# A change to a kernel

A Trainium2 kernel in raw Bass. Each change is traced through the code before it is run; then its result is given, and at the end why.

## The inputs

From the reference program:

~~~python
kernel_name = 'mk_sandwich_d1_jaxref_r4_856e08'
~~~

The reference program's inputs, by name, type and shape:

~~~text
L0_attn_hidden_states: float32 [4, 1024, 512]
L0_attn_W_in: float32 [512, 2048]
L0_attn_b_in: float32 [2048]
L0_attn_conv_w: float32 [4, 1024]
L0_attn_conv_b: float32 [1024]
L0_attn_W_x: float32 [1024, 160]
L0_attn_W_dt: float32 [128, 1024]
L0_attn_b_dt: float32 [1024]
L0_attn_W_out: float32 [1024, 512]
L0_attn_b_out: float32 [512]
L0_attn_a_log: float32 [1024, 16]
L0_attn_d_param: float32 [1024]
L0_ffn_SU_ug: float32 [512]
L0_ffn_SU_dp: float32 [2048]
L0_ffn_Wscale_ug: float32 [4096]
L0_ffn_Wscale_dp: float32 [512]
L0_ffn_W_up: float32 [2048, 512]
L0_ffn_W_gate: float32 [2048, 512]
L0_ffn_W_down: float32 [512, 2048]
~~~

## The kernel

This version passes the check below. Parts that the changes do not touch are left out, as marked.

~~~python
import concourse.bass as bass
from concourse import mybir
from contextlib import ExitStack
F32 = mybir.dt.float32
F32R = mybir.dt.float32r
ALU = mybir.AluOpType
ACT = mybir.ActivationFunctionType
P = 128
DM, DI, NST, DTR, KC = 512, 1024, 16, 128, 4
FF = 2048
BATCH, SEQ = 4, 1024
TOK = BATCH * SEQ
EPS = 1e-5
BIG = 3.0e38
T = 256
TB = T // P
NCH = TOK // T
CPB = SEQ // T
KT = DM // P
DT = DI // P
HALO = KC - 1
def wait_first(eng, sem, value, passed):
    eng.wait_ge(sem, value)
    eng.sem_inc(passed, 1)
def mamba_block(nc, x, W, scratch_bc, x2):
    ctx = ExitStack()
    with ctx:
# ... lines 28 to 31 left out
        def sem(name):
            return ctx.enter_context(nc.semaphore(name))
# ... lines 34 to 64 left out
        conv = [sb(f"conv{i}", [P, DT, T]) for i in range(2)]
        delta = [sb(f"delta{i}", [P, DT, T]) for i in range(2)]
# ... lines 67 to 71 left out
        NBG = 2
        NG = NST // NBG
        bb = [sb(f"bb{i}", [P, NBG, T]) for i in range(2)]
        dbx = [sb(f"dbx{i}", [P, DT, T]) for i in range(2)]
        h = [sb(f"h{i}", [P, DT, T]) for i in range(2)]
        da = sb("da", [P, DT, T])
        carry = sb("carry", [P, NST, DT])
        da0 = sb("da0", [P, NST, DT])
# ... lines 80 to 88 left out
        m_filled = sem("m_filled"); m_evac = sem("m_evac")
        conv_done = sem("conv_done"); gate_done = sem("gate_done")
        bc_stored = sem("bc_stored")
# ... lines 92 to 98 stand in the diff
        rstd2_done = sem("rstd2_done"); shift2_done = sem("shift2_done"); res_done = sem("res_done")
        z_done = sem("z_done")
        NLOAD = 13
        sp_passed, pe_passed, dve_passed, pool_passed = (sem(f"{e}_passed") for e in ("sp", "pe", "dve", "pool"))
# ... lines 103 to 105 left out
        O_XT, O_HID, O_CONV = 0, KT, KT + DT
# ... lines 107 to 111 left out
        def unit(c, i):
            if isinstance(c, int) and c < 0:
                return i
# ... lines 115 to 129 stand in the diff
            iteration(0, 0, False, True)
# ... lines 131 to 134 left out
        def run(eng, iteration, front0, epilogue):
            pair, finish = schedule(iteration, front0, epilogue)
            with eng.Fori(0, (NCH - 2) // 2) as p:
                pair(p)
            finish()
        @block.sync
        def _(sp):
# ... lines 142 to 152 left out
            def b_rows(c, g):
                sp.dma_start(bb[g % 2][:, :, :],
                             scratch_bc[bass.ds(c, 1), NBG * g:NBG * (g + 1), :].broadcast_to([P, NBG, T])
                             ).then_inc(bb_in[g % 2], 16)
# ... lines 157 to 161 left out
            def first_rows(c1, g, first):
                if g == 0:
                    wait_first(sp, bc_stored, 16 * TB * (c1 + 1), sp_passed)
                if not first:
                    wait_first(sp, dbx_done, (c1 - 1) * NST + NST - NBG + NBG * g, sp_passed)
                b_rows(c1, g)
# ... lines 168 to 171 left out
            def iteration(c, par, has_back, has_front):
                if has_front:
                    if isinstance(c, int) and c == 0:
                        wait_first(sp, m_filled, KT, sp_passed)
# ... lines 176 to 199 stand in the diff
                wait_first(sp, z_done, TB * NCH, sp_passed)
                sp.dma_start(x2[NCH - 1, :, :].rearrange("(a p) m -> p a m", p=P), xb[:, :, :]).then_inc(x2_stored, 16)
                wait_first(sp, x2_stored, 16 * NCH, sp_passed)
            run(sp, iteration, front0, epilogue)
        @block.tensor
        def _(pe):
# ... lines 206 to 219 left out
            def in_proj(c, i, column, src):
                take(i, unit(c, i))
                for kt in range(KT):
                    mm = pe.matmul(pM[:, slot_of(i), :], w_in[:, kt, column:column + P], src[:, kt, :],
                                   start=(kt == 0), stop=(kt == KT - 1))
                mm.then_inc(m_filled, 1)
            def hidden(c, dt, par):
                if dt == 0:
# ... lines 228 to 235 stand in the diff
                                   start=(k == 0), stop=(k == KC - 1))
                mm.then_inc(m_filled, 1)
            def x_proj(c, par):
                pe.wait_ge(conv_done, c + 2)
                take(O_DTIN, unit(c, O_DTIN))
                for dt in range(DT):
# ... lines 242 to 259 stand in the diff
                              start=True, stop=True).then_inc(m_filled, 1)
            def gates(c, dt, par, has_front):
                n = gate_unit(c, dt, has_front)
                take(dt, n)
                for kt in range(KT):
                    mm = pe.matmul(pM[:, slot_of(dt), :], w_in[:, kt, DI + dt * P:DI + (dt + 1) * P], xnT[par][:, kt, :],
                                   start=(kt == 0), stop=(kt == KT - 1))
                mm.then_inc(m_filled, 1)
# ... lines 268 to 277 left out
            def turn_y(c):
# ... lines 279 to 287 left out
            def out_proj(c, steps):
# ... lines 289 to 296 left out
            def iteration(c, par, has_back, has_front):
                for n in range(NST):
                    if n:
                        turn_h(c, n - 1)
# ... lines 301 to 325 stand in the diff
            def front0():
                pe.wait_ge(loaded, 16 * NLOAD)
                for kt in range(KT):
                    xT(-1, kt, 1)
                for dt in range(DT):
                    hidden(-1, dt, 1)
                pe.wait_ge(setup_d, DT * KC)
# ... lines 333 to 342 stand in the diff
            run(pe, iteration, front0, epilogue)
        @block.scalar
        def _(act):
# ... lines 346 to 357 left out
            def conv_out(c, dt, par):
                if dt == 0 and not (isinstance(c, int) and c < 1):
                    act.wait_ge(y_gated, c)
                full(O_CONV + dt, unit(c, O_CONV + dt))
                act.activation(conv[1 - par][:, dt, :], pM[:, (O_CONV + dt) % 4, :], ACT.Identity,
                               bias=b_conv[:, dt:dt + 1]).then_inc(m_evac, 1)
            def conv_silu(c, par):
                act.wait_ge(m_evac, unit(c, O_CONV + DT - 1) + 1)
                act.activation(conv[1 - par][:, :, :], conv[1 - par][:, :, :], ACT.Silu).then_inc(conv_done, 1)
            def x_proj(c, par):
                full(O_DTIN, unit(c, O_DTIN))
                if not (isinstance(c, int) and c < 0):
                    act.wait_ge(delta_done, c + 1)
                act.activation(dtin[:, :], pM[:, O_DTIN % 4, :], ACT.Copy).then_inc(m_evac, 1)
# ... lines 372 to 389 stand in the diff
                act.wait_ge(q_done, c + 2)
                act.activation(soft_w[:, :, :], soft_w[:, :, :], ACT.Ln).then_inc(ln_done, 1)
            def first_decay(c):
                act.wait_ge(da0_raw, c + 2)
                act.activation(da0[:, :, :], da0[:, :, :], ACT.Exp).then_inc(da0_done, 1)
            def exps(c, n, par, hf):
# ... lines 396 to 402 left out
            def gates(c, dt, has_front):
                if dt == 0 and not (isinstance(c, int) and c == 0):
                    act.wait_ge(out_mm, TB * c)
                full(dt, gate_unit(c, dt, has_front))
                act.activation(gate[:, dt, :], pM[:, dt % 4, :], ACT.Identity,
                               bias=b_in[:, DT + dt:DT + dt + 1]).then_inc(m_evac, 1)
            def late_gates(c, has_front, which):
                for dt in which:
                    gates(c, dt, has_front)
                if which and which[-1] == DT - 1:
                    act.wait_ge(m_evac, gate_unit(c, DT - 1, has_front) + 1)
# ... lines 414 to 446 stand in the diff
                xT(-1, 1)
                for dt in range(DT):
                    hidden(-1, dt, 1)
                for dt in range(DT):
# ... lines 451 to 463 stand in the diff
            def norm_stats(c):
# ... lines 465 to 470 left out
            def norm(c):
                dve.wait_ge(rstd_done, c + 2)
                for tb in range(TB):
                    dve.tensor_scalar(xb[:, tb, :], xb[:, tb, :], mv[:, tb, 0:1], rstd[:, tb:tb + 1],
                                      ALU.subtract, ALU.mult).then_inc(xn_done, 1)
            def halo(c):
# ... lines 477 to 487 left out
            def soft_end(c, par):
                dve.wait_ge(ln_done, c + 2)
                dve.tensor_tensor(soft_w[:, :, :], soft_w[:, :, :], soft_e, ALU.subtract).then_inc(lq_done, 1)
                dve.wait_ge(lq_done, c + 2)
# ... lines 492 to 498 stand in the diff
                for hf in range(2):
# ... lines 500 to 505 stand in the diff
                dve.wait_ge(scan_done, c * (NST * 2) + 2 * (n + 1))
                if not (isinstance(c, int) and c == 0):
                    dve.wait_ge(dbx_done, c * NST + n + 1)
                dve.tensor_scalar(carry[:, n, :], h[n % 2][:, :, T - 1], lim_now[:, 1:2], lim_now[:, 0:1],
                                  ALU.min, ALU.max).then_inc(carry_done, 1)
            def add_h(c, n, par):
# ... lines 512 to 530 left out
            def out_stats(c, tb):
                dve.wait_ge(out_mm, TB * (c - 1) + tb + 1)
                dve.bn_stats(stats2[:, tb, :], pX[:, tb, :]).then_inc(st2_done, 1)
                wait_first(dve, st2_done, TB * (c - 1) + tb + 1, dve_passed)
                dve.bn_aggr(mv2[:, tb, :], stats2[:, tb, :]).then_inc(mv2_done, 1)
            def out_norm(c):
# ... lines 537 to 541 left out
                for tb in range(TB):
                    dve.wait_ge(shift2_done, TB * (c - 1) + tb + 1)
                    dve.tensor_scalar(xb[:, tb, :], xb[:, tb, :], shift2[:, tb:tb + 1], None, ALU.add).then_inc(res_done, 1)
                for tb in range(TB):
                    dve.wait_ge(res_done, TB * (c - 1) + tb + 1)
                    dve.scalar_tensor_tensor(xb[:, tb, :], pX[:, tb, :], rstd2[:, tb:tb + 1], xb[:, tb, :],
# ... lines 548 to 571 stand in the diff
                    if has_front and n == 13:
                        soft_end(c, par)
            def front0():
                dve.wait_ge(setup_p, 7 + NCH // CPB + 1)
# ... lines 576 to 595 left out
        def _(pool):
            def rsqrt(c, which):
                m, ve, r, sm, sv, sr = ((mv, veps, rstd, mv_done, veps_done, rstd_done),
                                        (mv2, veps2, rstd2, mv2_done, veps2_done, rstd2_done))[which]
                wait_first(pool, sm, TB * (c + 1), pool_passed)
# ... lines 601 to 626 stand in the diff
                                   delta[1 - par][:, :, 0:1].rearrange("p d a -> p a d").broadcast_to([P, NST, DT]),
                                   ALU.mult).then_inc(da0_raw, 1)
            def one_plus_e(c):
# ... lines 630 to 659 stand in the diff
                for t in bcT:
# ... lines 661 to 665 left out
                for c in range(0, NCH + 1, CPB):
# ... lines 667 to 674 stand in the diff
            run(pool, iteration, front0, epilogue)
# ... lines 676 to 678 left out
NCH2 = TOK // T2
HALVES = 2
FH = FF // HALVES
FT = FH // P
def hadamard_block(nc, W, scratch_w):
    ctx = ExitStack()
    with ctx:
        def sb(name, shape, dt=F32):
            return ctx.enter_context(nc.sbuf_tensor(name, shape, dt))
        def sem(name):
            return ctx.enter_context(nc.semaphore(name))
# ... lines 690 to 713 left out
        before = [sum(len(s) for _, s in JOBS[:j]) for j in range(len(JOBS) + 1)]
# ... lines 715 to 788 left out
        def _(act):
# ... lines 790 to 797 left out
def ffn_block(nc, x2, W, scratch_w, scratch_part, out):
    ctx = ExitStack()
    with ctx:
# ... lines 801 to 804 left out
        def sem(name):
            return ctx.enter_context(nc.semaphore(name))
        wug = [sb(f"wug_{s}", [P, KT, 2 * FH], F32R) for s in ("hi", "lo")]
        wd = [sb(f"wd_{s}", [P, FT, DM], F32R) for s in ("hi", "lo")]
        stage = [sb(f"stage{i}", [P, FH]) for i in range(2)]
# ... lines 810 to 827 left out
        w_hi = sem("w_hi"); w_lo = sem("w_lo")
# ... lines 829 to 831 left out
        gate_mm = sem("gate_mm"); up_mm = sem("up_mm"); silu_done = sem("silu_done"); p_done = sem("p_done")
        p_hi = sem("p_hi"); p_lo = sem("p_lo")
        down_mm = sem("down_mm"); o_evac = sem("o_evac"); part_stored = sem("part_stored")
# ... lines 835 to 859 stand in the diff
            sp.dma_start(ident[:, :], W["ident"]).then_inc(small_in, 16)
            sp.dma_start(scale_ug[:, :], W["Wscale_ug"]).then_inc(small_in, 16)
            def load_xs(chunk, step_no):
                if not (isinstance(step_no, int) and step_no == 0):
                    wait_first(sp, xT_filled, KT * step_no, sp_passed)
                sp.dma_start(xs[:, :, :], x2[bass.ds(chunk, 1), :, :].rearrange("c (a p) m -> p (c a) m", p=P)).then_inc(xs_in, 16)
# ... lines 866 to 872 stand in the diff
                    sp.dma_start(rows(scratch_part), part[:, :, :]).then_inc(part_stored, 16)
                else:
                    if not (isinstance(ck, int) and ck == 0):
                        wait_first(sp, o_normed, TB2 * ck, sp_passed)
                        wait_first(sp, out_stored, 16 * ck, sp_passed)
                    sp.dma_start(part[:, :, :], rows(scratch_part)).then_inc(part_in, 16)
# ... lines 879 to 900 stand in the diff
                pool.tensor_scalar(ve[:, :, 0], m[:, :, 1], EPS, 1.0, ALU.add, ALU.mult).then_inc(v_sem, 1)
                pool.wait_ge(v_sem, count)
# ... lines 903 to 914 stand in the diff
            def front(step_no):
                pe.wait_ge(xn_done, TB2 * (step_no + 1))
                for kt in range(KT):
# ... lines 918 to 923 left out
            def step(half_no, ck, base, more):
                i = ck + base
                pe.wait_ge(x_lo, KT * (i + 1))
                for ft in range(FT):
# ... lines 928 to 933 stand in the diff
                                mm = pe.matmul(bank[ft % 2][:, :], wug[a][:, kt, lo:lo + P], xT[b][:, kt, :],
                                               start=(kt == 0 and n == 0), stop=(kt == KT - 1 and n == len(PASSES) - 1))
                        mm.then_inc(filled, 1)
# ... lines 937 to 942 stand in the diff
                    elif tb >= 2:
                        pe.wait_ge(o_evac, TB2 * i + tb - 1)
                    for ft in range(FT):
                        for n, (a, b) in enumerate(PASSES):
# ... lines 947 to 965 stand in the diff
                    act.activation(xT[0][:, kt, :], pT[kt % 2][:, :], ACT.Copy).then_inc(x_hi, 1)
            def step(half_no, ck, base, more):
# ... lines 968 to 973 stand in the diff
                    act.activation(s_gate[ft % 2][:, :], pg[ft % 2][:, :], ACT.Silu,
                                   scale=scale_ug[:, HT + f:HT + f + 1]).then_inc(silu_done, 1)
                    act.wait_ge(p_done, FT * i + ft + 1)
# ... lines 977 to 982 stand in the diff
                    for tb in range(TB2):
                        act.wait_ge(down_mm, TB2 * i + tb + 1)
# ... lines 985 to 999 stand in the diff
                    dve.bn_stats(stats[:, tb, :], xs[:, tb, :]).then_inc(st_done, 1)
                for tb in range(TB2):
                    wait_first(dve, st_done, TB2 * step_no + tb + 1, dve_passed)
                    dve.bn_aggr(mv[:, tb, :], stats[:, tb, :]).then_inc(mv_done, 1)
            def norm(step_no):
                dve.wait_ge(rstd_done, step_no + 1)
                for tb in range(TB2):
                    dve.tensor_scalar(xs[:, tb, :], xs[:, tb, :], mv[:, tb, 0:1], rstd[:, tb, :],
                                      ALU.subtract, ALU.mult).then_inc(xn_done, 1)
# ... lines 1009 to 1013 left out
            def front(step_no):
                norm_stats(step_no)
                norm(step_no)
                split_x(step_no)
            def step(half_no, ck, base, more):
# ... lines 1019 to 1024 stand in the diff
                        dve.wait_ge(p_lo, FT * i + ft - 1)
                    dve.scalar_tensor_tensor(p[ft % 2][:, :], pu[ft % 2][:, :], scale_ug[:, f:f + 1], s_gate[ft % 2][:, :],
                                             ALU.mult, ALU.mult).then_inc(p_done, 1)
# ... lines 1028 to 1033 stand in the diff
                        norm(i + 1)
                if more:
                    split_x(i + 1)
                if half_no:
# ... lines 1038 to 1048 left out
                    for tb in range(TB2):
                        dve.tensor_scalar(part[:, tb, :], part[:, tb, :], omv[:, tb, 0:1], orstd[:, tb, :],
                                          ALU.subtract, ALU.mult).then_inc(o_normed, 1)
# ... lines 1052 to 1058 stand in the diff
        'L0_ffn_W_down']
def kernel(**inputs):
# ... lines 1061 to 1077 left out
        elif short in ("W_up", "W_gate", "W_down"):
            a = a.T
        elif short in by_partition:
# ... lines 1081 to 1092 left out
    scratch_w = [nc.dram_tensor(f"scratch_w_{n}", shape, F32, kind="Internal").ap()
# ... lines 1094 to 1101 left out
~~~

## The check

Each version is built for the chip and then run in the instruction-level simulator with its race detector on. The run must end, and the outputs must be finite and agree with the reference within bounds. A version can fail by a data race, a semaphore race, a deadlock, NaN or inf, wrong values, a read of memory that it has not written, or a refusal by the build. The simulator fills memory that was never written with NaN and refuses most reads of bytes that still belong to an earlier tile.

## Change 1, to the kernel above

~~~diff
--- before.py
+++ after.py
@@ -92,7 +92,7 @@
         bb_in = [sem("bb_in0"), sem("bb_in1")]
         e_done = sem("e_done"); w_done = sem("w_done"); q_done = sem("q_done"); ln_done = sem("ln_done")
         lq_done = sem("lq_done"); delta_done = sem("delta_done"); u_done = sem("u_done")
-        da_done = sem("da_done"); da0_raw = sem("da0_raw"); da0_done = sem("da0_done"); inject_done = sem("inject_done"); prod_done = sem("prod_done"); dbx_done = sem("dbx_done"); scan_done = sem("scan_done")
+        da_done = sem("da_done"); da0_raw = sem("da0_raw"); da0_done = sem("da0_done"); inject_done = sem("inject_done"); prod_done = sem("prod_done"); dbx_done = sem("dbx_done"); half_done = sem("half_done"); scan_done = sem("scan_done")
         carry_done = sem("carry_done"); h_turned = sem("h_turned"); acc_done = sem("acc_done")
         y_turned = sem("y_turned"); y_skip = sem("y_skip"); y_gated = sem("y_gated"); out_mm = sem("out_mm")
         st2_done = sem("st2_done"); mv2_done = sem("mv2_done"); veps2_done = sem("veps2_done")
@@ -115,15 +115,19 @@
             return c * U_ALL + (U_FRONT + i)
         def gate_unit(c, i, has_front):
             return unit(c, i + (O_GATE if has_front else 0))
-        PE_GATES = {12: (0, 1), 13: (2, 3), 14: (4, 5)}
-        PE_GATES_LATE = {0: (6, 7)}
-        PE_HID = {2: (0, 1, 2), 3: (3, 4, 5), 4: (6, 7)}
-        PE_CONV = {5: (0, 1), 6: (2, 3), 7: (4, 5), 8: (6, 7)}
-        PE_OUT = {4: (0, 1), 5: (2, 3), 6: (4, 5), 7: (6, 7), 8: (8, 9), 9: range(10, 15), 11: range(15, 18)}
-        OUT_FIRST = (5, 11)
-        ACT_HID_MID = {4: (0, 1), 5: (4, 5), 6: (6, 7)}
-        ACT_HID_END = {4: (2, 3)}
-        ACT_CONV = {7: (0, 1), 8: (2, 3), 9: (4, 5), 10: (6, 7)}
+        PE_GATES = {14: (0, 1), 15: (2, 3, 4, 5)}
+        PE_GATES_LATE = {0: (6,), 1: (7,)}
+        PE_HID = {3: (0, 1, 2), 4: (3, 4, 5), 5: (6, 7)}
+        PE_CONV = {5: (0,), 6: (1, 2, 3), 7: (4, 5, 6), 8: (7,)}
+        PE_OUT = {9:range(3),11:range(3,7),12:range(7,11),13:range(11,15),14:range(15,18)}
+        ACT_GATES_MID = {}
+        ACT_GATES_END = {}
+        ACT_GATES_LATE_MID = {0: (0, 1)}
+        ACT_GATES_LATE_END = {0: (2, 3), 1: (4, 5), 2: (6, 7)}
+        ACT_HID_MID = {5: (2, 3), 6: (4, 5)}
+        ACT_HID_END = {4: (0, 1), 6: (6, 7)}
+        ACT_CONV_MID = {8: (2, 3)}
+        ACT_CONV_END = {7: (0, 1), 8: (4, 5), 9: (6, 7)}
         block = ctx.enter_context(nc.Block())
         def schedule(iteration, front0, epilogue):
             front0()
@@ -176,24 +180,25 @@
                     elif not isinstance(c, int):
                         wait_first(sp, m_filled, unit(c - 1, O_XT + KT - 1) + 1, sp_passed)
                     sp.dma_start(xb[:, :, :], x[bass.ds(c + 1, 1), :, :].rearrange("q (a p) m -> p (q a) m", p=P)).then_inc(x_in, 16)
+                def more_rows(groups):
+                    for g in groups:
+                        wait_first(sp, dbx_done, c * NST + NBG * (g - 1), sp_passed)
+                        b_rows(c, g)
+                more_rows(range(2, 4))
                 if has_back:
                     if has_front:
                         wait_first(sp, m_filled, unit(c, O_XT + KT - 1) + 1, sp_passed)
                     sp.dma_start(xb[:, :, :], x[bass.ds(c - 1, 1), :, :].rearrange("q (a p) m -> p (q a) m", p=P)).then_inc(res_in, 16)
-                def more_rows(groups):
-                    for g in groups:
-                        wait_first(sp, dbx_done, c * NST + NBG * (g - 1), sp_passed)
-                        b_rows(c, g)
-                more_rows(range(2, NG))
+                more_rows(range(4, NG - 1))
                 if has_front:
                     store_bc(c + 1)
+                more_rows([NG - 1])
+                if has_front:
                     first_rows(c + 1, 0, False)
+                    first_rows(c + 1, 1, False)
                 if has_back:
                     wait_first(sp, z_done, TB * c, sp_passed)
                     sp.dma_start(x2[bass.ds(c - 1, 1), :, :].rearrange("q (a p) m -> p (q a) m", p=P), xb[:, :, :]).then_inc(x2_stored, 16)
-                if has_front:
-                    first_rows(c + 1, 1, False)
-                if has_back:
                     wait_first(sp, x2_stored, 16 * c, sp_passed)
             def epilogue():
                 sp.dma_start(xb[:, :, :], x[NCH - 1, :, :].rearrange("(a p) m -> p a m", p=P)).then_inc(res_in, 16)
@@ -228,8 +233,8 @@
                     pe.wait_ge(m_evac, unit(c, O_XT + KT - 1) + 1)
                 in_proj(c, O_HID + dt, dt * P, xnT[1 - par])
             def conv_taps(c, dt):
-                if dt == 0:
-                    pe.wait_ge(m_evac, unit(c, O_HID + DT - 1) + 1)
+                if dt % 2 == 0:
+                    pe.wait_ge(m_evac, unit(c, O_HID + dt + 1) + 1)
                 take(O_CONV + dt, unit(c, O_CONV + dt))
                 for k in range(KC):
                     mm = pe.matmul(pM[:, slot_of(O_CONV + dt), :], diag[:, dt * KC + k, :], hid[:, dt, k:k + T],
@@ -242,18 +247,20 @@
                     mm = pe.matmul(pM[:, slot_of(O_DTIN), :], w_x[:, dt, 0:DTR], conv[1 - par][:, dt, :],
                                    start=(dt == 0), stop=(dt == DT - 1))
                 mm.then_inc(m_filled, 1)
+            def bc_proj(c, par):
                 for tb in range(TB):
                     for dt in range(DT):
                         mm = pe.matmul(pM[:, slot_of(O_BCT), tb * 2 * NST:(tb + 1) * 2 * NST],
                                        conv[1 - par][:, dt, tb * P:(tb + 1) * P], w_x[:, dt, DTR:],
                                        start=(dt == 0), stop=(dt == DT - 1))
                 mm.then_inc(m_filled, 1)
-            def dt_proj(c, par):
+            def turn_bc(c, par):
                 pe.wait_ge(m_evac, unit(c, O_BCT) + 1)
                 for tb in range(TB):
                     take(O_BC + tb, unit(c, O_BC + tb))
                     pe.transpose(pM[:, slot_of(O_BC + tb), 0:P], bcT[1 - par][:, :, :].rearrange("p a n -> p (a n)"),
                                  ident[:, :]).then_inc(m_filled, 1)
+            def dt_proj(c, par):
                 for dt in range(DT):
                     take(O_DT + dt, unit(c, O_DT + dt))
                     pe.matmul(pM[:, slot_of(O_DT + dt), :], w_dt[:, dt * P:(dt + 1) * P], dtin[:, :],
@@ -301,25 +308,28 @@
                     elif has_back:
                         turn_h(c - 1, NST - 1)
                     if has_back:
+                        if n == 1:
+                            turn_y(c)
                         for dt in PE_GATES_LATE.get(n, ()):
                             gates(c - 1, dt, 1 - par, True)
-                        if n == 1:
-                            turn_y(c)
-                        if n in OUT_FIRST:
-                            out_proj(c, PE_OUT[n])
                     if has_front:
-                        if n == 1:
+                        if n == 2:
                             for kt in range(KT):
                                 xT(c, kt, par)
                         for dt in PE_HID.get(n, ()):
                             hidden(c, dt, par)
                         for dt in PE_CONV.get(n, ()):
                             conv_taps(c, dt)
+                        if n == 9:
+                            if has_back:
+                                out_proj(c, PE_OUT[n])
+                            x_proj(c, par)
                         if n == 10:
-                            x_proj(c, par)
+                            bc_proj(c, par)
                         if n == 11:
+                            turn_bc(c, par)
                             dt_proj(c, par)
-                    if has_back and n in PE_OUT and n not in OUT_FIRST:
+                    if has_back and n in PE_OUT and not (n == 9 and has_front):
                         out_proj(c, PE_OUT[n])
                     for dt in PE_GATES.get(n, ()):
                         gates(c, dt, par, has_front)
@@ -333,10 +343,12 @@
                 for dt in range(DT):
                     conv_taps(-1, dt)
                 x_proj(-1, 1)
+                bc_proj(-1, 1)
+                turn_bc(-1, 1)
                 dt_proj(-1, 1)
             def epilogue():
                 turn_h(NCH - 1, NST - 1)
-                for dt in (6, 7):
+                for dt in sum(PE_GATES_LATE.values(), ()):
                     gates(NCH - 1, dt, (NCH - 1) % 2, False)
                 turn_y(NCH)
                 out_proj(NCH, range(TB * (DT + 1)))
@@ -372,18 +384,20 @@
                 full(O_BCT, unit(c, O_BCT))
                 act.activation(bcT[1 - par][:, 0:TB, :],
                                pM[:, O_BCT % 4, 0:TB * 2 * NST].rearrange("p (a n) -> p a n", a=TB), ACT.Copy).then_inc(m_evac, 1)
-            def dt_proj(c, par):
+            def turn_bc(c):
                 for tb in range(TB):
                     rows = slice(tb * 2 * NST, (tb + 1) * 2 * NST)
                     full(O_BC + tb, unit(c, O_BC + tb))
                     act.activation(bc[rows, :], pM[rows, (O_BC + tb) % 4, 0:P], ACT.Copy).then_inc(m_evac, 1)
+            def dt_proj(c, par):
                 for dt in range(DT):
                     full(O_DT + dt, unit(c, O_DT + dt))
                     act.activation(delta[1 - par][:, dt, :], pM[:, (O_DT + dt) % 4, :], ACT.Identity,
                                    bias=b_dt[:, dt:dt + 1]).then_inc(m_evac, 1)
-            def soft_exp(c, par):
+            def soft_abs(c, par):
                 act.wait_ge(m_evac, unit(c, O_DT + DT - 1) + 1)
                 act.activation(soft_e, delta[1 - par][:, :, :], ACT.Abs).then_inc(e_done, 1)
+            def soft_exp(c):
                 act.wait_ge(e_done, 2 * (c + 1) + 1)
                 act.activation(soft_e, soft_e, ACT.Exp, scale=-1.0).then_inc(e_done, 1)
             def soft_ln(c):
@@ -414,33 +428,44 @@
                     act.activation(gate[:, :, :], gate[:, :, :], ACT.Silu).then_inc(gate_done, 1)
             def iteration(c, par, has_back, has_front):
                 for n in range(NST):
-                    if has_front and n == 14:
-                        soft_ln(c)
+                    if n == 0 and not (isinstance(c, int) and c == 0):
+                        first_decay(c - 1)
                     exps(c, n, par, 0)
+                    if has_back:
+                        late_gates(c - 1, True, ACT_GATES_LATE_MID.get(n, ()))
+                    for dt in ACT_GATES_MID.get(n, ()):
+                        gates(c, dt, has_front)
                     if has_front:
                         for dt in ACT_HID_MID.get(n, ()):
                             hidden(c, dt, par)
-                        for dt in ACT_CONV.get(n, ()):
+                        for dt in ACT_CONV_MID.get(n, ()):
                             conv_out(c, dt, par)
-                        if n == 10:
-                            conv_silu(c, par)
                         if n == 12:
-                            x_proj(c, par)
-                    for dt in {14: (0, 1), 15: (2, 3)}.get(n, ()):
+                            turn_bc(c)
+                    exps(c, n, par, 1)
+                    if has_back:
+                        late_gates(c - 1, True, ACT_GATES_LATE_END.get(n, ()))
+                    for dt in ACT_GATES_END.get(n, ()):
                         gates(c, dt, has_front)
-                    if has_back:
-                        late_gates(c - 1, True, {0: (4, 5), 2: (6, 7)}.get(n, ()))
-                    if n == 0 and not (isinstance(c, int) and c == 0):
-                        first_decay(c - 1)
-                    exps(c, n, par, 1)
                     if has_front:
-                        if n == 2:
+                        if n == 3:
                             xT(c, par)
                         for dt in ACT_HID_END.get(n, ()):
                             hidden(c, dt, par)
+                        for dt in ACT_CONV_END.get(n, ()):
+                            conv_out(c, dt, par)
+                        if n == 9:
+                            conv_silu(c, par)
+                        if n == 11:
+                            x_proj(c, par)
                         if n == 12:
                             dt_proj(c, par)
-                            soft_exp(c, par)
+                        if n == 12:
+                            soft_abs(c, par)
+                        if n == 12:
+                            soft_exp(c)
+                        if n == 13:
+                            soft_ln(c)
             def front0():
                 act.wait_ge(loaded, 16 * NLOAD)
                 act.activation(a_neg[:, :, :], a_neg[:, :, :], ACT.Exp).then_inc(setup_a, 1)
@@ -451,13 +476,15 @@
                     conv_out(-1, dt, 1)
                 conv_silu(-1, 1)
                 x_proj(-1, 1)
+                turn_bc(-1)
                 dt_proj(-1, 1)
-                soft_exp(-1, 1)
+                soft_abs(-1, 1)
+                soft_exp(-1)
                 soft_ln(-1)
                 act.wait_ge(setup_d, DT * KC + 1)
                 first_decay(-1)
             def epilogue():
-                late_gates(NCH - 1, False, (4, 5, 6, 7))
+                late_gates(NCH - 1, False, range(DT))
             run(act, iteration, front0, epilogue)
         @block.vector
         def _(dve):
@@ -492,7 +519,8 @@
                 dve.scalar_tensor_tensor(delta[1 - par][:, :, :], delta[1 - par][:, :, :], 0.0, soft_w[:, :, :],
                                          ALU.max, ALU.add).then_inc(delta_done, 1)
             def scans(c, n):
-                dve.wait_ge(dbx_done, c * NST + n + 1)
+                if n:
+                    dve.wait_ge(dbx_done, c * NST + n + 1)
                 if not (isinstance(c, int) and c == 0 and n < 2):
                     dve.wait_ge(h_turned, c * (NST * TB) + TB * (n - 1))
                     dve.wait_ge(carry_done, c * NST + n - 1)
@@ -500,6 +528,8 @@
                     tiles = slice(hf * DT // 2, (hf + 1) * DT // 2)
                     row = lambda t: t[:, tiles, :].rearrange("p d t -> p (d t)")
                     dve.wait_ge(da_done, c * (NST * 2) + 2 * n + hf + 1)
+                    if n == 0:
+                        dve.wait_ge(*((half_done, c + 1) if hf == 0 else (dbx_done, c * NST + 1)))
                     dve.tensor_tensor_scan(row(h[n % 2]), row(da), row(dbx[n % 2]), 0.0,
                                            ALU.mult, ALU.add).then_inc(scan_done, 1)
             def save(c, n):
@@ -548,24 +578,24 @@
                                              ALU.mult, ALU.add).then_inc(z_done, 1)
             def iteration(c, par, has_back, has_front):
                 for n in range(NST):
+                    if n == 1 and has_front:
+                        norm_stats(c)
+                    if has_back and n == 0:
+                        add_h(c - 1, NST - 1, 1 - par)
+                        save(c - 1, NST - 1)
                     if n == 0 and has_front:
-                        norm_stats(c)
+                        halo(c)
                     scans(c, n)
-                    if n == 0:
-                        if has_back:
-                            add_h(c - 1, NST - 1, 1 - par)
-                            save(c - 1, NST - 1)
-                        if has_front:
-                            halo(c)
-                            norm(c)
-                    if n == 1 and has_back:
+                    if n == 2 and has_front:
+                        norm(c)
+                    if has_back and n == 1:
                         skip(c, par)
                     if n:
                         add_h(c, n - 1, par)
                         save(c, n - 1)
-                    if has_back and n in (9, 12):
-                        out_stats(c, (n - 9) // 3)
-                    if has_back and n == 13:
+                    if has_back and n in (13, 14):
+                        out_stats(c, n - 13)
+                    if has_back and n == 15:
                         out_norm(c)
                     if has_front and n == 12:
                         soft_q(c)
@@ -601,26 +631,48 @@
                 pool.tensor_scalar(ve[:, :], m[:, :, 1], EPS, 1.0, ALU.add, ALU.mult).then_inc(sv, 1)
                 pool.wait_ge(sv, c + 1)
                 pool.tensor_tensor(r[:, :], ve[:, :], half[:, :], ALU.pow).then_inc(sr, 1)
+            def make_u(c, par, i):
+                tiles = slice(i * DT // 2, (i + 1) * DT // 2)
+                if i == 0:
+                    pool.wait_ge(delta_done, c + 2)
+                    if not (isinstance(c, int) and c < 0):
+                        pool.wait_ge(dbx_done, NST * (c + 1))
+                pool.tensor_tensor(u[:, tiles, :], delta[par][:, tiles, :], conv[par][:, tiles, :], ALU.mult).then_inc(u_done, 1)
+            def product(c, n, tiles, done, count, save_count):
+                g = n // NBG
+                first = isinstance(c, int) and c == 0
+                rows = bb[g % 2][:, n % NBG:n % NBG + 1, :].broadcast_to([P, tiles.stop - tiles.start, T])
+                pool.tensor_tensor(dbx[n % 2][:, tiles, :], u[:, tiles, :], rows, ALU.mult).then_inc(done if first else prod_done, 1)
+                if first:
+                    return
+                if save_count is not None:
+                    pool.wait_ge(carry_done, save_count)
+                    pool.tensor_tensor(da0[:, n, :], da0[:, n, :], carry[:, n, :], ALU.mult).then_inc(inject_done, 1)
+                    pool.wait_ge(inject_done, save_count)
+                pool.wait_ge(prod_done, count)
+                pool.tensor_tensor(dbx[n % 2][:, tiles, 0], dbx[n % 2][:, tiles, 0], da0[:, n, tiles], ALU.add).then_inc(done, 1)
+            def first_product(c, par, i):
+                if i == 0:
+                    pool.wait_ge(bb_in[0], 16 * ((NG // 2) * c + 1))
+                    if not (isinstance(c, int) and c == 0):
+                        pool.wait_ge(scan_done, (c - 1) * (NST * 2) + 2 * (NST - 1))
+                make_u(c - 1, par, i)
+                pool.wait_ge(u_done, 2 * c + i + 1)
+                if i == 0 and not (isinstance(c, int) and c == 0):
+                    pool.wait_ge(da0_done, c + 1)
+                product(c, 0, slice(i * DT // 2, (i + 1) * DT // 2), (half_done, dbx_done)[i],
+                        (c - 1) * (NST + 1) + i + 1, (c - 1) * NST + 1 if i == 0 else None)
             def b_times_u(c, n, par):
                 g = n // NBG
                 if n % NBG == 0:
                     pool.wait_ge(bb_in[g % 2], 16 * ((NG // 2) * c + g // 2 + 1))
                 if not (isinstance(c, int) and c == 0 and n < 2):
                     pool.wait_ge(scan_done, c * (NST * 2) + 2 * (n - 1))
-                rows = bb[g % 2][:, n % NBG:n % NBG + 1, :].broadcast_to([P, DT, T])
-                if isinstance(c, int) and c == 0:
-                    pool.tensor_tensor(dbx[n % 2][:, :, :], u[:, :, :], rows, ALU.mult).then_inc(dbx_done, 1)
-                    return
-                pool.tensor_tensor(dbx[n % 2][:, :, :], u[:, :, :], rows, ALU.mult).then_inc(prod_done, 1)
-                if n == 0:
-                    pool.wait_ge(da0_done, c + 1)
-                pool.wait_ge(carry_done, (c - 1) * NST + n + 1)
-                pool.tensor_tensor(da0[:, n, :], da0[:, n, :], carry[:, n, :], ALU.mult).then_inc(inject_done, 1)
-                pool.wait_ge(inject_done, (c - 1) * NST + n + 1)
-                pool.wait_ge(prod_done, (c - 1) * NST + n + 1)
-                pool.tensor_tensor(dbx[n % 2][:, :, 0], dbx[n % 2][:, :, 0], da0[:, n, :], ALU.add).then_inc(dbx_done, 1)
+                product(c, n, slice(0, DT), dbx_done, (c - 1) * (NST + 1) + n + 2, (c - 1) * NST + n + 1)
             def decay0(c, par):
                 pool.wait_ge(delta_done, c + 2)
+                if not (isinstance(c, int) and c == -1):
+                    pool.wait_ge(dbx_done, NST * (c + 1))
                 if isinstance(c, int) and c == -1:
                     pool.wait_ge(setup_d, DT * KC + 1)
                 pool.tensor_tensor(da0[:, :, :], a_neg[:, :, :].rearrange("p d n -> p n d"),
@@ -630,30 +682,26 @@
                 pool.wait_ge(e_done, 2 * (c + 2))
                 wait_first(pool, bc_stored, 16 * TB * (c + 2), pool_passed)
                 pool.tensor_scalar(soft_w[:, :, :], soft_e, 1.0, 1.0, ALU.add, ALU.mult).then_inc(w_done, 1)
-            def make_u(c, par):
-                pool.wait_ge(delta_done, c + 2)
-                if not (isinstance(c, int) and c < 0):
-                    pool.wait_ge(dbx_done, NST * (c + 1))
-                pool.tensor_tensor(u[:, :, :], delta[1 - par][:, :, :], conv[1 - par][:, :, :], ALU.mult).then_inc(u_done, 1)
             def gating(c, par):
                 pool.wait_ge(y_skip, DT * c)
                 pool.wait_ge(gate_done, c)
                 pool.tensor_tensor(gate[:, :, :], conv[1 - par][:, :, :], gate[:, :, :], ALU.mult).then_inc(y_gated, 1)
             def iteration(c, par, has_back, has_front):
-                pool.wait_ge(u_done, c + 1)
+                first_product(c, par, 1)
                 for n in range(NST):
-                    b_times_u(c, n, par)
-                    if n == 1 and has_front:
+                    if n:
+                        b_times_u(c, n, par)
+                    if n == 3 and has_front:
                         rsqrt(c + 1, 0)
-                    if n == 3 and has_back:
+                    if n == 4 and has_back:
                         gating(c, par)
-                    if has_back and n == 13:
-                        rsqrt(c - 1, 1)
                     if has_front and n == 13:
                         one_plus_e(c)
                 if has_front:
-                    make_u(c, par)
                     decay0(c, par)
+                    first_product(c + 1, 1 - par, 0)
+                if has_back:
+                    rsqrt(c - 1, 1)
             def front0():
                 pool.memset(hid[:, :, :], 0.0).then_inc(setup_p, 1)
                 pool.memset(da[:, :, 0:1], 0.0).then_inc(setup_p, 1)
@@ -667,8 +715,8 @@
                     pool.memset(lim[:, c, :], 0.0).then_inc(setup_p, 1)
                 rsqrt(0, 0)
                 one_plus_e(-1)
-                make_u(-1, 1)
                 decay0(-1, 1)
+                first_product(0, 0, 0)
             def epilogue():
                 gating(NCH, NCH % 2)
                 rsqrt(NCH - 1, 1)
@@ -835,25 +883,37 @@
         ost_done = sem("o_st"); omv_done = sem("o_mv"); oveps_done = sem("o_veps"); orstd_done = sem("o_rstd")
         sp_passed, dve_passed, pool_passed = (sem(f"f_{e}_passed") for e in ("sp", "dve", "pool"))
         o_normed = sem("o_normed"); o_done = sem("o_done"); out_stored = sem("out_stored")
-        PIECES = 2 * KT + FT // 2
+        UG = FT
+        PIECES = UG + FT // 2
+        PC = 2 * P
         def piece(half_no, q):
-            if q < 2 * KT:
-                kt, which = divmod(q, 2)
-                src = scratch_w[which][kt * P:(kt + 1) * P, half_no * FH:(half_no + 1) * FH]
-                return src, lambda s: wug[s][:, kt, which * FH:(which + 1) * FH]
-            ft = 2 * (q - 2 * KT)
+            if q < UG:
+                j, which = q // 2, 1 - q % 2
+                src = scratch_w[which][:, half_no * FH + j * PC:half_no * FH + (j + 1) * PC].rearrange("(k p) f -> p k f", p=P)
+                return (src, stage[q % 2][:, :].rearrange("p (k f) -> p k f", k=KT),
+                        lambda s: wug[s][:, :, which * FH + j * PC:which * FH + (j + 1) * PC])
+            ft = 2 * (q - UG)
             src = scratch_w[2][half_no * FH + ft * P:half_no * FH + (ft + 2) * P, :].rearrange("(a p) m -> p a m", p=P)
-            return src, lambda s: wd[s][:, ft:ft + 2, :].rearrange("p a m -> p (a m)")
-        def run(eng, weights, first_front, step):
+            return src, stage[q % 2][:, :].rearrange("p (a m) -> p a m", a=2), lambda s: wd[s][:, ft:ft + 2, :]
+        def before_tile(half_no, ck, ft):
+            if half_no == 0 and ck_is(ck, 0) and ft < UG // 2:
+                return [(0, 2 * ft), (0, 2 * ft + 1)]
+            return []
+        def after_tile(half_no, ck, ft):
+            if ck_is(ck, 0) and ft >= UG // 2:
+                return [(half_no, UG // 2 + ft)]
+            if half_no + 1 < HALVES and ck_is(ck, NCH2 - 1) and ft % 2:
+                return [(half_no + 1, ft - 1), (half_no + 1, ft)]
+            return []
+        def ck_is(ck, value):
+            return isinstance(ck, int) and ck == value
+        def run(eng, first_front, step):
+            first_front(0)
             for half_no in range(HALVES):
-                weights(half_no)
-                first_front(half_no * NCH2)
                 step(half_no, 0, half_no * NCH2, True)
                 with eng.Fori(1, NCH2 - 1) as ck:
                     step(half_no, ck, half_no * NCH2, True)
-                step(half_no, NCH2 - 1, half_no * NCH2, False)
-        def nothing(*_):
-            return None
+                step(half_no, NCH2 - 1, half_no * NCH2, half_no + 1 < HALVES)
         block = ctx.enter_context(nc.Block())
         @block.sync
         def _(sp):
@@ -866,7 +926,9 @@
             def step(half_no, ck, base, more):
                 i = ck + base
                 if more:
-                    load_xs(ck + 1, i + 1)
+                    load_xs(0 if ck_is(ck, NCH2 - 1) else ck + 1, i + 1)
+                if half_no and ck_is(ck, 0):
+                    wait_first(sp, part_stored, 16 * NCH2, sp_passed)
                 rows = lambda t: t[bass.ds(ck, 1), :, :].rearrange("c (a p) m -> p (c a) m", p=P)
                 if half_no == 0:
                     wait_first(sp, o_evac, TB2 * (i + 1), sp_passed)
@@ -879,22 +941,18 @@
                     sp.dma_start(res[:, :, :], rows(x2)).then_inc(res_in, 16)
                     wait_first(sp, o_done, TB2 * (ck + 1), sp_passed)
                     sp.dma_start(rows(out), res[:, :, :]).then_inc(out_stored, 16)
-            def between(half_no):
-                if half_no:
-                    wait_first(sp, part_stored, 16 * NCH2, sp_passed)
-            run(sp, between, lambda base: load_xs(0, base), step)
+            run(sp, lambda step_no: load_xs(0, step_no), step)
             wait_first(sp, out_stored, 16 * NCH2, sp_passed)
         @block.gpsimd
         def _(pool):
             pool.memset(half[:, :], -0.5).then_inc(half_set, 1)
             pool.wait_ge(half_set, 1)
-            def weights(half_no):
-                for q in range(PIECES):
+            def loads(half_no, pieces):
+                for q in pieces:
                     n = half_no * PIECES + q
                     if n >= 2:
                         pool.wait_ge(w_lo, n - 1)
-                    src, _ = piece(half_no, q)
-                    dst = stage[q % 2][:, :] if q < 2 * KT else stage[q % 2][:, :].rearrange("p (a m) -> p a m", a=2)
+                    src, dst, _ = piece(half_no, q)
                     pool.dma_start(dst, src).then_inc(stage_in[q % 2], 16)
             def rsqrt(count, m, ve, r, m_sem, v_sem, r_sem):
                 wait_first(pool, m_sem, TB2 * count, pool_passed)
@@ -903,12 +961,24 @@
                 pool.tensor_tensor(r[:, :, 0], ve[:, :, 0], half[:, :], ALU.pow).then_inc(r_sem, 1)
             def front(step_no):
                 rsqrt(step_no + 1, mv, veps, rstd, mv_done, veps_done, rstd_done)
+            def first(step_no):
+                loads(0, range(2))
+                front(step_no)
             def step(half_no, ck, base, more):
+                last = half_no + 1 < HALVES and ck_is(ck, NCH2 - 1)
+                if half_no == 0 and ck_is(ck, 0):
+                    loads(0, range(2, UG))
+                if last:
+                    loads(half_no + 1, range(4))
                 if more:
                     front(ck + base + 1)
+                if last:
+                    loads(half_no + 1, range(4, UG + 2))
+                if ck_is(ck, 0):
+                    loads(half_no, range(UG + 2 if half_no else UG, PIECES))
                 if half_no:
                     rsqrt(ck + 1, omv, oveps, orstd, omv_done, oveps_done, orstd_done)
-            run(pool, weights, front, step)
+            run(pool, first, step)
         @block.tensor
         def _(pe):
             pe.wait_ge(small_in, 32)
@@ -928,6 +998,10 @@
                     for bank, which, freed, filled in ((pg, 1, silu_done, gate_mm), (pu, 0, p_done, up_mm)):
                         if ft >= 2:
                             pe.wait_ge(freed, FT * i + ft - 1)
+                        if half_no == 0 and ck_is(ck, 0) and ft % 2 == 0:
+                            pe.wait_ge(w_lo, ft + 2 - which)
+                        elif ck_is(ck, 0) and ft == 0:
+                            pe.wait_ge(w_lo, half_no * PIECES + UG)
                         for kt in range(KT):
                             for n, (a, b) in enumerate(PASSES):
                                 lo = which * FH + ft * P
@@ -937,6 +1011,8 @@
                 if more:
                     front(i + 1)
                 pe.wait_ge(p_lo, FT * (i + 1))
+                if ck_is(ck, 0):
+                    pe.wait_ge(w_lo, PIECES * (half_no + 1))
                 for tb in range(TB2):
                     if tb == 0 and not (isinstance(i, int) and i == 0):
                         pe.wait_ge(o_evac, TB2 * i)
@@ -947,19 +1023,19 @@
                             mm = pe.matmul(po[tb % 2][:, :], prod[a][:, ft, tb * P:(tb + 1) * P], wd[b][:, ft, :],
                                            start=(ft == 0 and n == 0), stop=(ft == FT - 1 and n == len(PASSES) - 1))
                     mm.then_inc(down_mm, 1)
-            run(pe, lambda half_no: pe.wait_ge(w_lo, PIECES * (half_no + 1)), front, step)
+            run(pe, front, step)
         @block.scalar
         def _(act):
             act.wait_ge(small_in, 32)
-            def weights(half_no):
-                for q in range(PIECES):
+            def weights(pieces):
+                for half_no, q in pieces:
                     act.wait_ge(stage_in[q % 2], 16 * (half_no * PIECES // 2 + q // 2 + 1))
-                    if half_no and q == 0:
-                        act.wait_ge(up_mm, NCH2 * FT)
-                    if half_no and q == 2 * KT:
+                    if half_no and q < UG:
+                        act.wait_ge(up_mm, (NCH2 - 1) * FT + 2 * (q // 2) + 2)
+                    if half_no and q == UG:
                         act.wait_ge(down_mm, NCH2 * TB2)
-                    _, dst = piece(half_no, q)
-                    act.activation(dst(0), stage[q % 2][:, :], ACT.Copy).then_inc(w_hi, 1)
+                    _, src, dst = piece(half_no, q)
+                    act.activation(dst(0), src, ACT.Copy).then_inc(w_hi, 1)
             def front(step_no):
                 for kt in range(KT):
                     act.wait_ge(xT_filled, KT * step_no + kt + 1)
@@ -968,6 +1044,7 @@
                 i = ck + base
                 for ft in range(FT):
                     f = half_no * FT + ft
+                    weights(before_tile(half_no, ck, ft))
                     act.wait_ge(gate_mm, FT * i + ft + 1)
                     if ft >= 2:
                         act.wait_ge(p_done, FT * i + ft - 1)
@@ -977,6 +1054,7 @@
                     if ft == 0 and not (isinstance(i, int) and i == 0):
                         act.wait_ge(down_mm, TB2 * i)
                     act.activation(prod[0][:, ft, :], p[ft % 2][:, :], ACT.Copy).then_inc(p_hi, 1)
+                    weights(after_tile(half_no, ck, ft))
                 if more:
                     front(i + 1)
                 if half_no == 0:
@@ -985,15 +1063,15 @@
                         if tb == 0 and not (isinstance(i, int) and i == 0):
                             act.wait_ge(part_stored, 16 * i)
                         act.activation(part[:, tb, :], po[tb % 2][:, :], ACT.Copy).then_inc(o_evac, 1)
-            run(act, weights, front, step)
+            run(act, front, step)
         @block.vector
         def _(dve):
             dve.wait_ge(small_in, 32)
-            def weights(half_no):
-                for q in range(PIECES):
+            def weights(pieces):
+                for half_no, q in pieces:
                     dve.wait_ge(w_hi, half_no * PIECES + q + 1)
-                    _, dst = piece(half_no, q)
-                    dve.tensor_tensor(dst(1), stage[q % 2][:, :], dst(0).bitcast(F32), ALU.subtract).then_inc(w_lo, 1)
+                    _, src, dst = piece(half_no, q)
+                    dve.tensor_tensor(dst(1), src, dst(0).bitcast(F32), ALU.subtract).then_inc(w_lo, 1)
             def norm_stats(step_no):
                 dve.wait_ge(xs_in, 16 * (step_no + 1))
                 for tb in range(TB2):
@@ -1019,6 +1097,7 @@
                 i = ck + base
                 for ft in range(FT):
                     f = half_no * FT + ft
+                    weights(before_tile(half_no, ck, ft))
                     dve.wait_ge(silu_done, FT * i + ft + 1)
                     dve.wait_ge(up_mm, FT * i + ft + 1)
                     if ft >= 2:
@@ -1028,6 +1107,7 @@
                     dve.wait_ge(p_hi, FT * i + ft + 1)
                     dve.tensor_tensor(prod[1][:, ft, :], p[ft % 2][:, :], prod[0][:, ft, :].bitcast(F32),
                                       ALU.subtract).then_inc(p_lo, 1)
+                    weights(after_tile(half_no, ck, ft))
                     if more and ft == 2:
                         norm_stats(i + 1)
                     if more and ft == 4:
@@ -1052,7 +1132,7 @@
                     for tb in range(TB2):
                         dve.wait_ge(o_normed, TB2 * ck + tb + 1)
                         dve.tensor_tensor(res[:, tb, :], res[:, tb, :], part[:, tb, :], ALU.add).then_inc(o_done, 1)
-            run(dve, weights, front, step)
+            run(dve, front, step)
 _INS = ['L0_attn_hidden_states', 'L0_attn_W_in', 'L0_attn_b_in', 'L0_attn_conv_w', 'L0_attn_conv_b', 'L0_attn_W_x',
         'L0_attn_W_dt', 'L0_attn_b_dt', 'L0_attn_W_out', 'L0_attn_b_out', 'L0_attn_a_log', 'L0_attn_d_param',
         'L0_ffn_SU_ug', 'L0_ffn_SU_dp', 'L0_ffn_Wscale_ug', 'L0_ffn_Wscale_dp', 'L0_ffn_W_up', 'L0_ffn_W_gate',
~~~

### Trace

1. Hunks in order.
   - New semaphore `half_done`.
   - New PE/ACT placement tables for gates, hidden, conv and out_proj.
   - SP reorders `more_rows`, `store_bc`, `first_rows` and the x2 store.
   - `conv_taps` waits per pair of hidden tiles; PE `x_proj`/`dt_proj` split into `bc_proj` and `turn_bc`.
   - PE and ACT loops reordered (`pM` units, `gate`, `conv`, `delta`); all ACT gate evacuations move to the next iteration.
   - DVE: `scans` n=0 waits per half; `norm_stats`, `norm`, `halo`, `add_h`, `out_stats`, `out_norm` move.
   - Pool: `make_u` and product n=0 in two halves, the first taken in the previous iteration; `prod_done` gets 17 per chunk; `rsqrt(c-1,1)` goes last.
   - FFN: weight pieces reshaped to 256 columns, loads and splits interleaved with tiles (`stage`, `wug`, `wd`, `w_lo`).

2. Pool counts. For c=0, half 0 increments `half_done`, half 1 `dbx_done`, with no `prod_done`. For c=1, `(c - 1) * (NST + 1) + i + 1` gives 1 and 2, and n=1..15 gives 3..17. c=2 starts at 18. `inject_done` rises once per n because half 1 passes `None`, so `(c-1)*NST+n+1` still holds. `u_done` is 2 per chunk and the wait is `2 * c + i + 1`. `dbx_done` stays 16 per chunk. Counts agree.

3. Is `u` or `dbx[0]` overwritten early? `first_product(c+1, 1-par, 0)` waits `scan_done` c*32+30, so scan n=14, the last reader of `dbx[0]`, has ended. `make_u` waits `dbx_done` 16(c+1), so every product on `u` has ended. Half 1 runs later on the same engine, behind those waits. Parity: the call passes `1 - par` and reads `delta[1-par]`, as before; the next iteration's own `par` names the same buffer. `bb[0]` is next overwritten by g=2, after `dbx_done` c*16+2, which follows half 1.

4. Scan n=0 reads half 0 after `half_done` c+1 and half 1 after `dbx_done` c*16+1. `da0[:, 0, :]` is injected whole in half 0; half 1 reads it afterwards. `decay0` now carries its own `dbx_done` wait, replacing the one it had behind `make_u`. Closed.

5. Does the iteration boundary form a cycle? PE n=15 gates 4 and 5 need gates 0 and 1 evacuated, which ACT does at n=0 of c+1, after `first_decay(c)` and `exps(c+1,0,0)`. `first_decay` needs `decay0(c)`, hence product 15, hence scan 13. The bodies of `exps` and `turn_h` are left out; by the da reuse, the exp needs scan 15, which needs `turn_h(c,13)`, issued before PE's gates. DVE's `add_h(c,15)`, now before scan 0, needs `turn_h(c,15)`, which PE issues once gates 4 and 5 pass. None of these depends on DVE's n=0, so no cycle.

6. DVE n=15 `out_norm` needs Pool's `rsqrt(c-1,1)`, now behind `first_product(c+1)`. That needs `da0_done` (ACT n=0, before any new scan), `carry_done` c*16+1 (old), and `bb_in[0]`. SP issues that row load before waiting on `z_done`. `first_rows(c+1,1)` needs only `dbx_done` 16(c+1), already issued by Pool. No cycle.

7. SP middle. g=7 is loaded after `store_bc(c+1)`, which needs ACT `turn_bc` at n=12. ACT reaches it with scan 11; product 14 is the first to need g=7. Pool's `one_plus_e` after product 13 needs the same store and ACT's `soft_exp` at n=12. Neither needs product 14. g=2,3 come before the `m_filled` wait for xT, so Pool reaches `rsqrt(c+1,0)` at n=3. That product needs only scan 1, while DVE waits in `norm` at n=2 after scan 2. Closed.

8. Do the `pM` units keep one order on both engines? PE: late gates at n=0,1; xT n=2; hidden 3-5; conv 5-8; DTIN 9, BCT 10, BC and DT 11. ACT: gates by n=2, xT 3, hidden 4-6, conv 7-9, DTIN/BCT 11, BC 12, DT 12. Same order. With four slots, conv 0 at PE n=5 needs hidden 4, evacuated by ACT at n=6 after scan 5. Scan 5 needs `turn_h(c,3)`, done at PE n=4. Conv 6 at n=7 needs conv 2, evacuated at ACT n=8 after scan 7, needing `turn_h(c,5)` from PE n=6. x_proj at n=9 needs `conv_silu` at ACT n=9, after scan 8 and `turn_h(c,6)`. DT4 at n=11 needs ACT n=12 end, after scan 11 and `turn_h(c,9)`. All earlier.

9. `conv_taps` with odd dt has no wait, yet its even neighbour waited for `dt + 1`. Every PE_CONV order is ascending. Closed.

10. Gates read `xnT[par]`, now until n=1 of c+1. ACT's xT overwrites that buffer at n=3, after PE's transposes at n=2, which follow gate 7 on PE; the Trainium skill says matmuls complete in program order. `gate` is rewritten only after `out_mm` TB*c, and PE_OUT still covers steps 0-17 by n=14. `out_stats` at n=13 needs step 8, done at PE n=12.

11. Could `soft_e` alias `gate`, now read by out_proj until n=14? Its definition is left out. In the passing version ACT wrote gates 0 and 1 at n=14 with no wait on `lq_done`, while DVE's `soft_end` could still read `soft_e`; such an alias would already race. A slice of another retired buffer remains possible, and its use around n=12-13 is nearly unchanged. Likely closed, not proved.

12. `turn_bc` overwrites `bc` with no printed DMA wait. ACT passed `soft_ln` of the previous chunk, which needed `q_done`, behind `w_done`, behind `bc_stored`. Closed.

13. FFN pieces. FT=8, UG=8, PIECES=12, PC=256; 4*256 fills the 1024-wide stage, and wd pieces are 2*512. Even q is gate (`which`=1). PE at ft=2 waits w_lo 3 for gate and 4 for up: pieces 2 and 3, the right pair. Copies keep matching 3-D shapes. Before tiles 0-3 pieces 0-7 are split; after tiles 4-7 pieces 8-11; PE waits 12 before the down matmuls.

14. Is Pool stuck? It loads 2-7, the last waiting w_lo 6, met at DVE ft=2. `front(1)` then needs `norm_stats` at ft=2, placed before piece 8 is needed. DVE takes piece 8 after ft=4 and then calls `norm`; Pool issues rsqrt before that load. Closed.

15. Half change. In the last chunk of half 0, pieces 12-15 load first; n=15 waits w_lo 14, met after ft=1. `front` follows, with stats at ft=2; then n=16..21, the last waiting w_lo 20, met after ft=7. ACT waits `up_mm` (NCH2-1)*8+2 for pieces 0,1 after ft=1, so the overwritten wug columns are read out. PE then waits w_lo 20 at half 1's ft=0. wd waits `down_mm` NCH2*TB2. Pieces 22, 23 load after `front` in half 1 and wait w_lo 21, 22, met after ft=4,5. SP waits `part_stored` before reading `scratch_part`. Closed.

16. Nothing found. The riskiest new access is the first half product into `dbx[0]` and `u` across iterations, closed by the `scan_done` and `dbx_done` waits in `first_product` and `make_u`. Remaining doubt lies in bodies left out (`exps`, `turn_h`, `halo`, `turn_y`). The forecast is a pass.

Verdict before the run: it passes the check (chance of passing: 82 in 100).

### Result

The version passed the check.

## Why change 1 passed

A near version deadlocked:

~~~text
DeadlockException: Deadlock detected!
simulate(): machine quiescent with 46 timeline(s) still parked — deadlock:
  core 0 I-6807: parked on SemWait { wait: SyncWait { sync_type: semaphore, id: 190, ant_name: Some("o_evac"), wait_mode: sem_ge_imm, wait_value: Some(4), wait_reg: None }, receive_overhead_ns: 0 }
  core 0 I-6930: parked on SemWait { wait: SyncWait { sync_type: semaphore, id: 171, ant_name: Some("w_lo"), wait_mode: sem_ge_imm, wait_value: Some(10), wait_reg: None }, receive_overhead_ns: 8 }
[cut]
~~~

From that version to this one:

~~~diff
--- before.py
+++ after.py
@@ -966,10 +966,15 @@
                 front(step_no)
             def step(half_no, ck, base, more):
+                last = half_no + 1 < HALVES and ck_is(ck, NCH2 - 1)
                 if half_no == 0 and ck_is(ck, 0):
-                    loads(0, range(2, PIECES))
-                if half_no == 0 and ck_is(ck, NCH2 - 1):
-                    loads(1, range(PIECES))
+                    loads(0, range(2, UG))
+                if last:
+                    loads(half_no + 1, range(4))
                 if more:
                     front(ck + base + 1)
+                if last:
+                    loads(half_no + 1, range(4, UG + 2))
+                if ck_is(ck, 0):
+                    loads(half_no, range(UG + 2 if half_no else UG, PIECES))
                 if half_no:
                     rsqrt(ck + 1, omv, oveps, orstd, omv_done, oveps_done, orstd_done)
~~~

The Pool queue is where this change could most easily have hung. `front` (the `rsqrt` for the next token chunk) shares that queue with the weight loads, and load n first waits `pool.wait_ge(w_lo, n - 1)`.

In the near version, `loads(0, range(2, PIECES))` put loads 2 to 11 ahead of `front(1)`. Load 11 waits for `w_lo` 10, the value in the message. That needs piece 9, which DVE splits after ft=5. At ft=4 DVE splits piece 8, making `w_lo` 9, then enters `norm`, which waits `rstd_done`. The increment it needs comes from `front(1)`, behind load 11: a cycle. The parked `o_evac` wait of 4 is likely downstream, on SP.

Here `loads(0, range(2, UG))` stops at load 7, whose `w_lo` 6 is met before DVE's tile ft=2. `front` follows, and pieces 8 to 11 load afterwards.

The half change is cut the same way. `loads(half_no + 1, range(4))` ends with a wait for `w_lo` 14, met after ft=1. The near version's `loads(1, range(PIECES))` would have stopped at load 18, which needs `w_lo` 17 from after ft=5 (not run). The rule comes from the code's waits and the message.

On a chip. No chip run of this version is shown, and a pass in the simulator leaves that open.

The trace in hindsight. The forecast was right. Step 14 decided it, and step 15 did the same for the half change. Recounted: load 7 waits `w_lo` 6, met by pieces 4 and 5 before ft=2; load 15 waits 14; load 21 waits 20, met after ft=7; loads 22 and 23 wait 21 and 22, met after ft=4 and ft=5. No step's conclusion is proved false, but one reason in step 7 does not hold: products up to n=3 read only g=0 and g=1 (`g = n // NBG`), so Pool reaches `rsqrt` at n=3 whether or not g=2 and g=3 are loaded early.

Step 16 ranked the half product into `dbx[0]` as the riskiest access, while the near run broke at the place step 14 had closed. Steps 5, 7 and 8 leaned on the left-out bodies of `exps` and `turn_h`, and step 11 on an unseen definition of `soft_e`. The pass settles those doubts for the simulator only.

To carry over. When loads are interleaved with compute on an in-order queue, find the last load ahead of each other job on that queue. Check that its semaphore count can be reached before the consumer blocks on that job.
